# A change to a kernel

A Trainium2 kernel in Tile for eight cores. Each change is traced through the code before it is run; then its result is given, and at the end why.

## The inputs

From the reference program:

~~~python
kernel_name = 'mk_sandwich_d1_jaxref_r8_35c113'
~~~

The reference program's inputs, by name, type and shape, before any split over the cores:

~~~text
L0_attn_x: bfloat16 [2, 1024, 128]
L0_attn_Wq: bfloat16 [128, 128]
L0_attn_bq: bfloat16 [128]
L0_attn_Wk: bfloat16 [128, 128]
L0_attn_bk: bfloat16 [128]
L0_attn_Wv: bfloat16 [128, 128]
L0_attn_bv: bfloat16 [128]
L0_attn_Wo: bfloat16 [128, 128]
L0_attn_bo: bfloat16 [128]
L0_ffn_Wqkv: bfloat16 [6, 128, 3072]
L0_ffn_q_scale: bfloat16 [6, 64]
L0_ffn_k_scale: bfloat16 [6, 64]
L0_ffn_Wo: bfloat16 [6, 1024, 128]
L0_ffn_ln_g: bfloat16 [6, 128]
L0_ffn_ln_b: bfloat16 [6, 128]
L0_ffn_W1: bfloat16 [6, 128, 682]
L0_ffn_b1: bfloat16 [6, 682]
L0_ffn_W2: bfloat16 [6, 341, 128]
L0_ffn_b2: bfloat16 [6, 128]
~~~

## The kernel

This version passes the check below. Parts that the changes do not touch are left out, as marked.

~~~python
import numpy as np
import ml_dtypes
import concourse.bass as bass
import concourse.tile as tile
from concourse import mybir
BF = mybir.dt.bfloat16
F32 = mybir.dt.float32
I32 = mybir.dt.int32
A = mybir.AluOpType
AF = mybir.ActivationFunctionType
X = mybir.AxisListType.X
G = [list(range(8))]
DEPTH = 6
NEG = -1e30
def input_shard_spec():
    return {"L0_attn_x": (None, ("core_a", "core_b", "hbm"), None)}
def _consts():
    i = np.arange(32)[:, None]
    jj = np.arange(64)[None, :]
    ms = np.where((jj >= i) & (jj <= i + 32), 0.0, NEG)
    ms = np.tile(ms, (4, 1))
    ms0 = ms.copy()
# ... lines 23 to 31 left out
    for c in range(8):
        core[c, :, :64] = ms0 if c == 0 else ms
        core[c, :, 64:] = mt0 if c == 0 else mt
    p = np.arange(128)
    com = {}
    com["ident"] = np.eye(128)
    com["center"] = np.eye(128) - 1.0 / 128
    com["mean"] = np.full((128, 128), 1.0 / 128)
    com["idlo"] = np.eye(128) * (np.arange(128) < 64)
    com["idup"] = np.eye(128) * (np.arange(128) >= 64)
# ... lines 42 to 56 left out
    inv = 1.0 / 10000.0 ** (half / 64)
    fr = t[:, None] * inv[None]
    base = (half + 0.4 * 64) / (1.4 * 64)
    sc = base[None] ** ((t[:, None] - 512) / 16.0)
    cos, sin = np.cos(fr), np.sin(fr)
    cc = np.concatenate
    cos, sin = 256 * cos, 256 * sin
    rot = np.stack([
        8 * cc([cos * sc, cos * sc], 1), 8 * cc([-sin * sc, sin * sc], 1),
        cc([cos / sc, cos / sc], 1), cc([-sin / sc, sin / sc], 1)], 1)
    rot = rot.reshape(8, 128, 256).astype(np.float32)
    return core.astype(ml_dtypes.bfloat16), com, offs, rot
BIAS = {}
POOLW = ()
LAT = {"PE": .18, "ACT": .14, "DVE": .13, "POOL": .1, "SP": .1, "NOP": 0.0}
CLS = {"dq": 2, "tq": 3, "e": 2, "S": 4, "T": 4, "pt": 2, "O": 4, "sm": 3, "f": 2, "h": 4}
PAIR = ("S", "O")
NBANK, NPAIR = 7, 6
COLS = {"dq": 512, "tq": 64, "e": 64, "pt": 64, "ot": 64, "S": 24, "S0": 24, "F": 32, "O": 16, "tv": 512, "h": 384, "hb": 768, "wop0": 1024, "wop": 256, "f20": 200, "f2": 384, "f": 128, "var": 128}
class Unit:
    pass
class Graph:
    def __init__(self):
        self.units, self.wr, self.tid = [], {}, 0
    def unit(self, eng, dur, fn, r=(), w=(), alloc=(), free=(), cls=None, slots=0, tbl=None):
        un = Unit()
        un.eng, un.dur, un.fn, un.r, un.w, un.alloc, un.free, un.cls, un.slots, un.tbl = eng, dur, fn, list(r), list(w), list(alloc), list(free), cls, slots, tbl
        un.i = len(self.units)
        un.dummy, un.scale = False, 1
        un.tid, self.tid = self.tid, self.tid + 1
        self.units.append(un)
        for k in un.w:
            self.wr.setdefault(k, []).append(un)
        return un
    def schedule(self):
        for un in self.units:
            un.deps = [d for k in un.r for d in self.wr[k]]
# ... lines 94 to 110 left out
        for un in self.units:
            un.prio += 30.0 * (un.tbl == "P")
        for un in self.units:
            un.prio += BIAS.get(un.tid, 0.0)
        engs = ["PE", "ACT", "DVE", "POOL", "SP", "NOP"]
        free_at = {e: 0.0 for e in engs}
        ready = {e: [] for e in engs}
# ... lines 118 to 126 left out
        while n < len(self.units):
            best = None
            for e in engs:
                for un in ready[e]:
                    t = max(free_at[e] + (1.28 if un.tbl not in (None, "P", cur) else 0.0), un.rt)
                    pick = None
                    if un.alloc:
# ... lines 134 to 212 left out
def kernel(tc, ins, outs):
    nc = tc.nc
    v, s, g, te = nc.vector, nc.scalar, nc.gpsimd, nc.tensor
# ... lines 216 to 222 left out
    with st:
        cp = st.enter_context(tc.sbuf_pool(name="const", bufs=1))
# ... lines 225 to 228 left out
        def psum(b, nm, dt=F32, m=1):
            shape = [128, 512 if dt == F32 else 1024] if m == 1 else [128, 2, 512]
            return pa.tile(shape, dt, name=nm, tag=f"b{b}{m}", bufs=1, offset=2048 * b)
        def bank(name, dt=F32):
            turn[0] += 1
            return psum(turn[0] % 8, name, dt)
        small = bank
        xin = cp.tile([128, 2, 128], BF, name="xin")
        nc.sync.dma_start(out=xin[:], in_=ins["L0_attn_x"].rearrange("n p d -> p n d"))
        com = cp.tile([128, com_np.shape[1]], BF, name="com")
        nc.scalar.dma_start(out=com[:], in_=com_d[:, :])
        c_ = {k: com[:, o:o + n] for k, (o, n) in OFF.items()}
        wr = cp.tile([128, 4, 128], BF, name="wr")
        for n, nm in enumerate(["Wk", "Wv", "Wq", "Wo"]):
            nc.sync.dma_start(out=wr[:, n, :], in_=ins["L0_attn_" + nm][:, :])
        brow = cp.tile([128, 3, 128], BF, name="brow")
# ... lines 245 to 247 left out
        bq = cp.tile([128, 1], BF, name="bq")
        nc.sync.dma_start(out=bq[:], in_=ins["L0_attn_bq"][:].rearrange("(p o) -> p o", o=1))
        qs = cp.tile([128, 2, DEPTH, 64], BF, name="qs")
        nc.sync.dma_start(out=qs[:, 0], in_=ins["L0_ffn_q_scale"][:, :].rearrange("(o l) d -> o l d", o=1).to_broadcast([128, DEPTH, 64]))
        nc.sync.dma_start(out=qs[:, 1], in_=ins["L0_ffn_k_scale"][:, :].rearrange("(o l) d -> o l d", o=1).to_broadcast([128, DEPTH, 64]))
        wqkv = [cp.tile([128, 3072], BF, name=f"wqkv{i}") for i in range(3)]
        wo = [cp.tile([128, 8, 128], BF, name=f"wo{i}") for i in range(3)]
        w1 = [cp.tile([128, 2, 384], BF, name=f"w1_{i}") for i in range(3)]
        w2 = [cp.tile([128, 3, 128], BF, name=f"w2_{i}") for i in range(3)]
        lng = cp.tile([128, DEPTH], BF, name="lng")
        lnb = cp.tile([128, DEPTH], BF, name="lnb")
        bb = cp.tile([128, 384], BF, name="bb")
# ... lines 260 to 263 left out
        def load_a(l, j):
            nc.sync.dma_start(out=wqkv[l % 3][:, 1024 * j:1024 * j + 1024], in_=ins["L0_ffn_Wqkv"][l, :, 1024 * j:1024 * j + 1024])
        def load_o(l):
            nc.sync.dma_start(out=wo[l % 3][:], in_=ins["L0_ffn_Wo"][l].rearrange("(c p) d -> p c d", p=128))
        def load_f(l):
            nc.sync.dma_start(out=w1[l % 3][:, :, :341], in_=ins["L0_ffn_W1"][l].rearrange("p (h f) -> p h f", h=2))
            nc.sync.dma_start(out=w2[l % 3][:, 0:2, :], in_=ins["L0_ffn_W2"][l, 0:256].rearrange("(c p) d -> p c d", p=128))
            nc.sync.dma_start(out=w2[l % 3][:85, 2, :], in_=ins["L0_ffn_W2"][l, 256:341])
        pid_s = nc.sync.partition_id()
        core = cp.tile([128, 128], BF, name="core")
        nc.sync.dma_start(out=core[:], in_=core_d[bass.ds(pid_s, 1), :, :].rearrange("o p f -> p (o f)"))
        rot = cp.tile([128, 4, 64], F32, name="rot")
        nc.sync.dma_start(out=rot[:], in_=rot_d[bass.ds(pid_s, 1), :, :].rearrange("o p (f d) -> p (o f) d", f=4))
        for nm, t in (("ln_g", lng), ("ln_b", lnb)):
            nc.sync.dma_start(out=t[:], in_=ins["L0_ffn_" + nm][:, :].rearrange("l d -> d l"), allow_slow_non_contiguous=True)
        nc.sync.dma_start(out=bb[0:12, 0:341], in_=ins["L0_ffn_b1"][:, :].rearrange("l (h f) -> (l h) f", h=2))
        nc.sync.dma_start(out=bb[32:38, 0:128], in_=ins["L0_ffn_b2"][:, :])
        eps5 = cp.tile([128, 1], F32, name="eps5")
        v.memset(eps5[:], 1e-5)
        tiny = cp.tile([128, 1], F32, name="tiny")
        v.memset(tiny[:], 1e-30)
        row0 = c_["ident"][:, 0:1].to_broadcast([128, 128])
        evs = cp.tile([128, 8, 18], F32, name="evs")
        every = cp.tile([128, 8, 256], BF, name="every")
        eva = cp.tile([128, DEPTH, 2, 9, 1], BF, name="eva")
        evx = cp.tile([128, DEPTH, 2, 9, 1], BF, name="evx")
        evk = cp.tile([128, 2, 2, 9, 256], BF, name="evk")
        evh = cp.tile([128, DEPTH, 2, 9, 32], BF, name="evh")
        vt = [[cp.tile([128, 2, 8, 65], BF, name=f"vt{n}{i}") for i in range(2)] for n in range(2)]
        vp = [[cp.tile([128, 3, 8, 65], BF, name=f"vp{n}{i}") for i in range(2)] for n in range(2)]
        xbt = [[cp.tile([128, 161], BF, name=f"xb{n}{i}") for i in range(3)] for n in range(2)]
        vas = [cp.tile([128, 129], BF, name=f"va{n}") for n in range(2)]
        for t in vas:
            g.memset(t[:, 128:129], 1.0)
        for a in xbt:
            for t in a:
                g.memset(t[0:64, 160:161], 0.0)
                g.memset(t[64:128, 32:33], 0.0)
# ... lines 302 to 309 left out
        pid_v = v.partition_id()
        cc = st.enter_context(tc.collective(replica_groups=G, shared_outs=[t[:] for t in (evs, every, eva, evx, evk, evh)], sems=12 * DEPTH + 3))
        slot_of = {}
        def send(ev, src, key, pat="R p f -> S p R f"):
            slot_of[key] = cc.sems[len(slot_of)]
            return cc.remote_dma_broadcast_einops(ev, src, remote_sem=slot_of[key], repeat=pat)
        def arrive(ev, key, inc):
            cc.wait_inc(slot_of[key], inc, acquire=[ev])
        def rstd_tok(var, nm, w=2):
            t = wp.tile([128, w], F32, name=nm)
            s.activation(t[:], var, AF.Ln, bias=eps5[:])
            s.activation(t[:], t[:], AF.Exp, scale=-0.5)
            return t
        def ln_tok(src, dst, nm):
            mv = wp.tile([128, 2, 2], F32, name="mv")
            for n in range(2):
                bs = wp.tile([128, 6], F32, name="bs")
                v.bn_stats(bs[:], src(n))
                v.bn_aggr(mv[:, n], bs[:])
            r = rstd_tok(mv[:, :, 1], "rs" + nm)
            for n in range(2):
                v.tensor_scalar(dst(n), src(n), mv[:, n, 0:1], r[:, n:n + 1], A.subtract, A.mult)
        E_ = mybir.EngineType
        st.enter_context(tc.manual_schedule(engines={E_.PE, E_.Activation, E_.DVE, E_.Pool}))
        s.preload_act_table_set("natural_log_exp_and_others")
        xn = wp.tile([128, 2, 128], BF, name="xn")
        ln_tok(lambda n: xin[:, n, :], lambda n: xn[:, n, :], "a")
        wt = cp.tile([128, 4, 128], BF, name="wt")
        pt = small("pt", BF)
        for n in range(2):
            te.transpose(pt[:, n * 128:(n + 1) * 128], wr[:, n, :], c_["ident"])
        s.copy(wt[:, 0:2].rearrange("p a b -> p (a b)"), pt[:, :256])
        xnT = wp.tile([128, 256], BF, name="xnT")
        px = small("px", BF)
        for n in range(2):
            te.transpose(px[:, n * 128:(n + 1) * 128], xn[:, n, :], c_["ident"])
        v.tensor_copy(xnT[:], px[:, :256])
        kvs = wp.tile([128, 2, 9], F32, name="kvs")
        kv = [bank("kv") for _ in range(2)]
        kvp = [bank("kvp") for _ in range(2)]
        es = [wp.tile([128, 128], F32, name="phe") for _ in range(2)]
        rr = [wp.tile([128, 128], F32, name="phr") for _ in range(2)]
        pk = [wp.tile([128, 128], BF, name="pk") for _ in range(2)]
        kvm = [wp.tile([128, 8, 16], F32, name="kvm") for _ in range(2)]
        for n in range(2):
            te.matmul(kv[n][:, 0:256], row0, brow[:, 0:2, :].rearrange("o a b -> o (a b)"), start=True, stop=False)
            te.matmul(kv[n][:, 0:256], xnT[:, n * 128:(n + 1) * 128], wt[:, 0:2, :].rearrange("p a b -> p (a b)"), start=False, stop=True)
        for n in range(2):
            s.activation(es[n][:], kv[n][:, 0:128], AF.Exp)
            s.copy(vas[n][:, 0:128], kv[n][:, 128:256])
            v.tensor_scalar(rr[n][:], kv[n][:, 0:128], 0.0, None, A.max)
            v.scalar_tensor_tensor(pk[n][:], es[n][:], 1.0, rr[n][:], A.min, A.add)
            te.matmul(kvp[n][:, 0:129], pk[n][:], vas[n][:], start=True, stop=True)
        for n in range(2):
            v.tensor_tensor(kvm[n][:], kvp[n][:, 0:128].rearrange("p (h e) -> p e h", h=16), c_["bd"][:, None, :].to_broadcast([128, 8, 16]), A.mult)
            v.tensor_reduce(kvs[:, n, 0:8], kvm[n][:], X, A.add)
            s.copy(kvs[:, n, 8:9], kvp[n][:, 128:129])
        inc = send(evs[:], kvs[:].rearrange("p n f -> p (n f)"), "evs")
        arrive(evs[:], "evs", inc)
        pt2 = small("pt", BF)
        for n in range(2):
            te.transpose(pt2[:, n * 128:(n + 1) * 128], wr[:, 2 + n, :], c_["ident"])
        s.copy(wt[:, 2:4].rearrange("p a b -> p (a b)"), pt2[:, :256])
        bqf = cp.tile([128, 1], F32, name="bqf")
# ... lines 374 to 378 left out
        load_f(0)
        qp = small("qp")
        te.matmul(qp[:, 0:256], wt[:, 2, :], xnT[:], start=True, stop=True)
        e = wp.tile([128, 256], F32, name="phe2")
        r = wp.tile([128, 256], F32, name="phr2")
        phq = wp.tile([128, 256], BF, name="phq")
        s.activation(e[:], qp[:, 0:256], AF.Exp, bias=bqf[:])
        v.tensor_scalar(r[:], qp[:, 0:256], bqf[:], 0.0, A.add, A.max)
        v.scalar_tensor_tensor(phq[:], e[:], 1.0, r[:], A.min, A.add)
        tab = cp.tile([128, 4, DEPTH, 64], BF, name="tab")
        for l0, l1 in ((0, 1), (1, DEPTH)):
            for f in range(4):
                q_ = qs[:, f // 2, l0:l1].rearrange("p l (b d) -> p l b d", b=2)
                if f % 2:
                    q_ = q_[:, :, ::-1]
                g.tensor_tensor(tab[:, f, l0:l1].rearrange("p l (b d) -> p l b d", b=2), rot[:, f][:, None, :].to_broadcast([128, l1 - l0, 64]).rearrange("p l (b d) -> p l b d", b=2), q_, A.mult)
        lngf = cp.tile([128, DEPTH], F32, name="lngf")
        v.tensor_copy(lngf[:], lng[:])
        kvt = wp.tile([128, 2, 9], F32, name="kvt")
        v.tensor_reduce(kvt[:].rearrange("p n f -> p (n f)"), evs[:].rearrange("p r f -> p f r"), X, A.add)
        kbd, zbd = [], []
        for n in range(2):
            k_ = wp.tile([128, 16, 8], BF, name="kbd")
            v.tensor_tensor(k_[:], kvt[:, n, None, 0:8].to_broadcast([128, 16, 8]), c_["bd"][:, :, None].to_broadcast([128, 16, 8]), A.mult)
            z_ = wp.tile([128, 16], BF, name="zbd")
            s.mul(z_[:], c_["bd"], kvt[:, n, 8:9])
            kbd.append(k_)
            zbd.append(z_)
        x1 = cp.tile([128, 2, 128], F32, name="x1")
        lat = wp.tile([128, 2, 128], F32, name="lat")
        aos = [bank("ao"), bank("ao")]
        lo2 = bank("lo")[:, 0:288].rearrange("p (n f) -> p n f", n=2)
        lob = wp.tile([128, 2, 128], BF, name="lob")
        for n in range(2):
            te.matmul(aos[n][:, 0:128], row0, brow[:, 2, :], start=True, stop=False)
        for n in range(2):
            te.matmul(lo2[:, n, 0:128], phq[:, n * 128:(n + 1) * 128], kbd[n][:].rearrange("p a b -> p (a b)"), start=True, stop=True)
            te.matmul(lo2[:, n, 128:144], phq[:, n * 128:(n + 1) * 128], zbd[n][:], start=True, stop=True)
        nr = wp.tile([128, 2, 16], F32, name="nr")
        v.tensor_scalar(nr[:], lo2[:, :, 128:144], 1e-6, None, A.add)
        v.reciprocal(nr[:], nr[:])
        v.tensor_tensor(lob[:].rearrange("p n (h e) -> p n h e", h=16), lo2[:, :, 0:128].rearrange("p n (h e) -> p n h e", h=16), nr[:, :, :, None].to_broadcast([128, 2, 16, 8]), A.mult)
        pt = small("pt", BF)
        for n in range(2):
            te.transpose(pt[:, n * 128:(n + 1) * 128], lob[:, n, :], c_["ident"])
        lot = wp.tile([128, 2, 128], BF, name="lot")
        v.tensor_copy(lot[:].rearrange("p a b -> p (a b)"), pt[:, 0:256])
        for n in (1, 0):
            te.matmul(aos[n][:, 0:128], lot[:, n, :], wt[:, 3, :], start=False, stop=True)
        mvs = wp.tile([128, 4, 2], F32, name="mvs")
        rsd = wp.tile([128, 4], F32, name="rsd")
        x0 = wp.tile([128, 2, 128], BF, name="x0")
        def stat(src, k):
            bs = wp.tile([128, 6], F32, name="bs2", bufs=4)
            v.bn_stats(bs[:], src)
            v.bn_aggr(mvs[:, k], bs[:])
            s.activation(rsd[:, k:k + 1], mvs[:, k, 1:2], AF.Ln, bias=eps5[:])
            s.activation(rsd[:, k:k + 1], rsd[:, k:k + 1], AF.Exp, scale=-0.5)
        def norm(dst, src, k):
            v.tensor_scalar(dst, src, mvs[:, k, 0:1], rsd[:, k:k + 1], A.subtract, A.mult)
        stat(aos[1][:, 0:128], 1)
        stat(aos[0][:, 0:128], 0)
        norm(lat[:, 1], aos[1][:, 0:128], 1)
        v.tensor_tensor(x1[:, 1], lat[:, 1], xin[:, 1], A.add)
        stat(x1[:, 1], 3)
        norm(lat[:, 0], aos[0][:, 0:128], 0)
        v.tensor_tensor(x1[:, 0], lat[:, 0], xin[:, 0], A.add)
        norm(x0[:, 1], x1[:, 1], 3)
        stat(x1[:, 0], 2)
        x1p = cp.tile([128, 2, 128], F32, name="x1p")
# ... lines 449 to 451 left out
        XF = [cp.tile([128, 161], BF, name=f"XF{n}") for n in range(2)]
        def lo_(t):
            return t[0:64, 32:160]
        def up_(t):
            return t[64:128, 32:160] if any(t is y for y in XF) else t[64:128, 33:161]
        def op_(t):
            return t[:, 32:160]
        for n in (1, 0):
            if n == 0:
                norm(x0[:, 0], x1[:, 0], 2)
            pt = small("ptf", BF)
            te.transpose(pt[:, 0:128], x0[:, n, :], c_["ident"])
            v.tensor_copy(up_(xbt[n][0]), pt[64:128, 0:128])
            s.copy(lo_(xbt[n][0]), pt[0:64, 0:128])
        G_ = Graph()
        TT, TS = v.tensor_tensor, v.tensor_scalar
        wt_ = {}
        def W_(key, shape, dt, name, bufs):
            if key not in wt_:
                wt_[key] = wp.tile(shape, dt, name=name, bufs=bufs)
            return wt_[key]
        xbs = {}
        def X_(l, st, n):
            if (l, st) == (DEPTH, "a"):
                return XF[n]
            return xbt[n][(2 * l + (st == "b")) % 3]
        pm = {}
        GR = ((0, 4), (4, 8))
        def layer(l):
            wl = [[("la", l, j)] if l else [] for j in range(3)]
            wb, wf = ([("lo", l)], [("lw", l)]) if l else ([], [])
            G_.tid = 100
            W, wo_, w1_, w2_ = wqkv[l % 3], wo[l % 3], w1[l % 3], w2[l % 3]
            u = G_.unit
            last = l == DEPTH - 1
            def tile_(n):
                N = (l, n)
                vt_, vp_ = vt[n][l % 2], vp[n][l % 2]
                QT = lambda: W_(("qT", N), [128, 8, 128], BF, f"qT{n}", 2)
                KT = lambda: W_(("kT", N), [128, 8, 160], BF, f"kT{n}", 2)
                xa = lambda: op_(X_(l, "a", n))
                xd = [("x", l, "a", n), ("xh", l, "a", n)]
                def norms(hf):
                    K = (l, n, hf)
                    for i in range(2):
                        def f(bk, i=i):
                            d = pm["dq", K, i] = psum(bk[0], "dq")
                            for c in range(4):
                                cc = hf * 8 + i * 4 + c
                                te.matmul(d[:, c * 128:(c + 1) * 128], W[:, cc * 128:(cc + 1) * 128], xa(), start=True, stop=True)
                        u("PE", .22, f, r=xd + wl[hf], w=[("dq", K, i)], alloc=[("dq", K, i)], cls="dq", slots=8)
                        def f(bk, i=i):
                            sq = W_(("sq", K, i), [128, 4, 128], BF, f"sq{n}", 4)
                            s.activation(sq[:].rearrange("p a b -> p (a b)"), pm["dq", K, i][:], AF.Square, scale=256.0)
                        u("ACT", .48, f, r=[("dq", K, i)], w=[("sq", K)], free=[("dq", K, i)])
                    def f(bk):
                        ss = pm["ss", K] = psum(bk[0], "ss")
                        for c in range(8):
                            te.matmul(ss[:, 2 * c:2 * c + 2], wt_["sq", K, c // 4][:, c % 4], c_["two"], start=True, stop=True)
                    u("PE", .35, f, r=[("sq", K)], w=[("ss", K)], alloc=[("ss", K)], cls="sm", slots=16)
                    def f(bk):
                        y = W_(("y", K), [128, 16], F32, f"y{n}{hf}", 2)
                        s.activation(y[:], pm["ss", K][:, 0:16], AF.Ln, bias=tiny[:])
                    u("ACT", .18, f, r=[("ss", K)], w=[("y1", K)], free=[("ss", K)], tbl="E")
                    def f(bk):
                        s.activation(wt_["y", K][:], wt_["y", K][:], AF.Exp, scale=-0.5)
                    u("ACT", .11, f, r=[("y1", K)], w=[("y", K)], tbl="E")
                def rope(hf, gi):
                    K = (l, n, hf)
                    R = (l, n, hf, gi)
                    c0, c1 = GR[gi]
                    m = c1 - c0
                    h = 2 * m
                    TA, TB = tab[:, 2 * hf, l], tab[:, 2 * hf + 1, l]
                    def f(bk):
                        t = pm["tq", R] = psum(bk[0], "tq")
                        o = hf * 1024 + c0 * 128
                        te.matmul(t[:, 0:m * 128], xa(), W[:, o:o + m * 128], start=True, stop=True)
                    u("PE", .04 + .055 * m, f, r=xd + wl[hf], w=[("tq", R)], alloc=[("tq", R)], cls="tq", slots=2)
                    def f(bk):
                        qn = W_(("qn", R), [128, 8, 64], BF, "qn", 5)
                        v.scalar_tensor_tensor(qn[:, 0:h], wt_["y", K][:, 2 * c0:2 * c1, None].to_broadcast([128, h, 64]), 1e12 / 256.0, pm["tq", R][:, 0:h * 64].rearrange("p (h d) -> p h d", h=h), A.min, A.mult)
                    u("DVE", .06 + .133 * m, f, r=[("tq", R), ("y", K)], w=[("qn", R)], free=[("tq", R)])
                    def f(bk):
                        uu = W_(("u", R), [128, 8, 64], BF, "u", 5)
                        TT(uu[:, 0:h], wt_["qn", R][:, 0:h], TA[:, None, :].to_broadcast([128, h, 64]), A.mult)
                    u("DVE", .06 + .067 * m, f, r=[("qn", R)], w=[("u", R)])
                    def f(bk):
                        w = W_(("w", R), [128, 8, 64], BF, "w", 5)
                        (g.tensor_tensor if hf == 0 else TT)(w[:, 0:h].rearrange("p h (b d) -> p h b d", b=2), wt_["qn", R][:, 0:h].rearrange("p h (b d) -> p h b d", b=2)[:, :, ::-1], TB[:, None, :].to_broadcast([128, h, 64]).rearrange("p h (b d) -> p h b d", b=2), A.mult)
                    if hf == 0:
                        u("POOL", .07 + .29 * m, f, r=[("qn", R)], w=[("w", R)])
                    else:
                        u("DVE", .06 + .067 * m, f, r=[("qn", R)], w=[("w", R)])
                    if False:
                        def f(bk):
                            a = W_(("a", R), [128, 8, 64], BF, "a", 4)
                            g.tensor_tensor(a[:, 0:h], wt_["u", R][:, 0:h], wt_["w", R][:, 0:h], A.add)
                        u("POOL", .07 + .29 * m, f, r=[("u", R), ("w", R)], w=[("a", R)])
                        def f(bk):
                            e = pm["e", R] = psum(bk[0], "e", BF)
                            af = wt_["a", R][:].rearrange("p h d -> p (h d)")
                            for c in range(m):
                                te.transpose(e[:, c * 128:(c + 1) * 128], af[:, c * 128:(c + 1) * 128], c_["ident"])
                        u("PE", .066 * m, f, r=[("a", R)], w=[("e", R)], alloc=[("e", R)], cls="e", slots=2 * m)
                    else:
                        def f(bk):
                            e = pm["e", R] = psum(bk[0], "e")
                            uf, wf = wt_["u", R][:].rearrange("p h d -> p (h d)"), wt_["w", R][:].rearrange("p h d -> p (h d)")
                            for c in range(m):
                                te.matmul(e[:, c * 128:(c + 1) * 128], uf[:, c * 128:(c + 1) * 128], c_["ident"], start=True, stop=False)
                                te.matmul(e[:, c * 128:(c + 1) * 128], wf[:, c * 128:(c + 1) * 128], c_["ident"], start=False, stop=True)
                        u("PE", .125 * m, f, r=[("u", R), ("w", R)], w=[("e", R)], alloc=[("e", R)], cls="e", slots=4 * m)
                    def f(bk):
                        dst = QT()[:, c0:c1] if hf == 0 else KT()[:, c0:c1, 32:160]
                        s.copy(dst, pm["e", R][:, 0:m * 128].rearrange("p (c t) -> p c t", c=m))
# ... lines 568 to 570 left out
                        def f(bk, k=k):
                            t = pm["tv", N, k] = psum(bk[0], "tv")
                            te.matmul(t[:], xa(), W[:, 2048 + k * 512:2048 + (k + 1) * 512], start=True, stop=True)
                        u("PE", .27, f, r=xd + wl[2], w=[("tv", N, k)], alloc=[("tv", N, k)], cls="tq", slots=2)
                        def f(bk, k=k):
                            s.copy(vt_[:, :, 4 * k:4 * k + 4, 0:64], pm["tv", N, k][:].rearrange("p (c r d) -> p r c d", c=4, r=2))
                        u("ACT", .48, f, r=[("tv", N, k)], w=[("v", N)], free=[("tv", N, k)])
                    def f(bk):
                        t = pm["tw", N] = psum(bk[0], "tw")
                        Wr = W[:, 2048:3072].rearrange("p (c r d) -> p r c d", c=8, r=2)
                        for r in range(2):
                            te.matmul(t[64 * r:64 * r + 64, :].rearrange("p (c d) -> p c d", c=8), X_(l, "a", n)[:, 0:64], Wr[:, r], start=True, stop=True, skip_group_check=True)
                    u("PE", .48, f, r=xd + wl[2] + [("xw", l, n)], w=[("tw", N)], alloc=[("tw", N)], cls="tq", slots=4)
                    def f(bk):
                        s.copy(vp_[:, 0, :, 0:64], pm["tw", N][:].rearrange("p (c d) -> p c d", c=8))
                    u("ACT", .48, f, r=[("tw", N)], w=[("vh", N)], free=[("tw", N)])
                    def f(bk):
                        for d0, d1, sl, s0, r in ((0, 64, 1, 32, 0), (64, 128, 1, 32, 1), (0, 64, 2, 64, 0), (64, 128, 2, 0, 1)):
                            nc.sync.dma_start(out=vp_[d0:d1, sl], in_=vt_[s0:s0 + d1 - d0, r])
                    u("SP", .8, f, r=[("v", N)], w=[("vp0", N)])
                    u("NOP", 2.0, None, r=[("vp0", N)], w=[("vp", N)])
                def vv(r, w, c):
                    R = slice(64 * r, 64 * r + 64)
                    if (r, w) in ((0, 1), (1, 3)):
                        return vt_[R, r, c]
                    return vp_[R, {0: 0, 2: 1}.get(w, 2), c]
# ... lines 597 to 601 left out
                def ksend(gi):
                    c0, c1 = GR[gi]
                    m = c1 - c0
                    def f(bk):
                        ks = W_(("ksend", N), [128, 8, 32], BF, f"ksend{n}", 2)
                        g.tensor_copy(ks[:, c0:c1], KT()[:, c0:c1, 128:160])
                    u("POOL", .07 + .035 * m, f, r=[("qk", (l, n, 1, gi))], w=[("ks", N)])
                for gi in range(2):
                    ksend(gi)
                def f(bk):
                    inc = send(evk[:, l % 2, n, 1:9], wt_["ksend", N][:].rearrange("p a b -> p (a b)"), ("k", N))
                    arrive(evk[:, l % 2, n, 1:9], ("k", N), inc)
# ... lines 614 to 616 left out
                def f(bk):
                    v.tensor_copy(KT()[:, :, 0:32], evk[:, l % 2, n, bass.ds(pid_v, 1), :].rearrange("p o (a b) -> p (o a) b", b=32))
                u("DVE", .2, f, r=[("evk", N)], w=[("kh", N)])
                vee()
                def att(gi):
# ... lines 622 to 624 left out
                    MS, MT = core[:, 0:64], core[:, 64:128]
                    def f(bk):
                        qT, kT = QT(), KT()
                        S = pm["S", Ng] = psum(bk[0], "S", m=2)
                        for r in range(2):
                            te.matmul(S[:, r, 0:m * 64].rearrange("p (c k) -> p c k", c=m), c_["ident"], MS[:, None, :].to_broadcast([128, m, 64]), start=True, stop=True)
                        for c in range(m):
                            for w in range(1, 4):
                                for r in range(2):
                                    o = 32 * w
                                    te.matmul(S[32 * w:32 * w + 32, r, c * 64:c * 64 + 64], qT[64 * r:64 * r + 64, c0 + c, o:o + 32], kT[64 * r:64 * r + 64, c0 + c, o:o + 64], start=False, stop=True, skip_group_check=True)
                    u("PE", .10 + .12 * m, f, r=[("qk", (l, n, 0, gi)), ("qk", (l, n, 1, gi))], w=[("S0", Ng)], alloc=[("S", Ng)], cls="S", slots=4 + 12 * m)
                    def f(bk):
                        qT, kT, S = QT(), KT(), pm["S", Ng]
                        for c in range(m):
                            for r in range(2):
                                te.matmul(S[0:32, r, c * 64:c * 64 + 64], qT[64 * r:64 * r + 64, c0 + c, 0:32], kT[64 * r:64 * r + 64, c0 + c, 0:64], start=False, stop=True, skip_group_check=True)
                    u("PE", .02 + .05 * m, f, r=[("S0", Ng), ("kh", N)], w=[("S", Ng)], slots=4 * m)
                    def f(bk):
                        mp = W_(("mp", Ng), [128, 2, 4], BF, "mp", 4)
                        v.tensor_reduce(mp[:, :, 0:m], pm["S", Ng][:, :, 0:m * 64].rearrange("p r (c k) -> p r c k", c=m), X, A.max, negate=True)
                    u("DVE", .06 + .134 * m, f, r=[("S", Ng)], w=[("mp", Ng)])
                    def f(bk):
                        for r in range(2):
                            te.matmul(pm["S", Ng][:, r, 0:m * 64].rearrange("p (c k) -> p c k", c=m), c_["ident"], wt_["mp", Ng][:, r, 0:m, None].to_broadcast([128, m, 64]), start=False, stop=True, skip_group_check=True)
                    u("PE", .03 + .06 * m, f, r=[("mp", Ng)], w=[("F", Ng)], slots=4)
                    def f(bk):
                        P_ = W_(("P", Ng), [128, 4, 2, 64], BF, "P", 4)
                        s.activation(P_[:, 0:m].rearrange("p c r k -> p r c k"), pm["S", Ng][:, :, 0:m * 64].rearrange("p r (c k) -> p r c k", c=m), AF.Exp)
                    u("ACT", .05 + .107 * m, f, r=[("F", Ng)], w=[("P", Ng)], free=[("S", Ng)], tbl="E")
                    def f(bk):
                        pt = pm["pt", Ng] = psum(bk[0], "ptp", BF)
                        for c in range(m):
                            te.transpose(pt[:, c * 128:(c + 1) * 128], wt_["P", Ng][:, c].rearrange("p r k -> p (r k)"), c_["ident"])
                    u("PE", .066 * m, f, r=[("P", Ng)], w=[("pt", Ng)], alloc=[("pt", Ng)], cls="pt", slots=2 * m)
                    def f(bk):
                        PT = W_(("PT", Ng), [128, 4, 128], BF, "PT", 4)
                        (s.copy if pte == "ACT" else v.tensor_copy)(PT[:, 0:m].rearrange("p c t -> p (c t)"), pm["pt", Ng][:, 0:m * 128])
                    pte = "DVE"
                    u(pte, .05 + .071 * m, f, r=[("pt", Ng)], w=[("PT", Ng)], free=[("pt", Ng)])
                    def f(bk):
                        O = pm["O", Ng] = psum(bk[0], "O", m=2)
                        PT = wt_["PT", Ng]
                        for c in range(m):
                            for w in range(4):
                                for r in range(2):
                                    te.matmul(O[32 * w:32 * w + 32, r, c * 65:c * 65 + 65], PT[64 * r:64 * r + 64, c, 32 * w:32 * w + 32], vv(r, w, c0 + c), start=(c == 0), stop=True, skip_group_check=True)
                    u("PE", .16 * m, f, r=[("PT", Ng), ("v", N), ("vp", N), ("vh", N)], w=[("O", Ng)], alloc=[("O", Ng)], cls="O", slots=16 * m)
                    def f(bk):
                        rd = W_(("rd", Ng), [128, 2, 4, 1], F32, "rd", 4)
                        v.reciprocal(rd[:, :, 0:m], pm["O", Ng][:, :, 0:m * 65].rearrange("p r (c d) -> p r c d", d=65)[:, :, :, 64:65])
                    u("DVE", .1, f, r=[("O", Ng)], w=[("rd", Ng)])
                    def f(bk):
                        On = W_(("On", Ng), [128, 4, 2, 64], BF, "On", 4)
                        TT(On[:, 0:m].rearrange("p c r d -> p r c d"), pm["O", Ng][:, :, 0:m * 65].rearrange("p r (c d) -> p r c d", d=65)[:, :, :, 0:64], wt_["rd", Ng][:, :, 0:m].to_broadcast([128, 2, m, 64]), A.mult)
                    u("DVE", .06 + m * .134, f, r=[("rd", Ng)], w=[("On", Ng)], free=[("O", Ng)])
                    def f(bk):
                        ot = pm["ot", Ng] = psum(bk[0], "ot", BF)
                        On = wt_["On", Ng][:].rearrange("p c r d -> p (c r d)")
                        for c in range(m):
                            te.transpose(ot[:, c * 128:(c + 1) * 128], On[:, c * 128:(c + 1) * 128], c_["ident"])
                    u("PE", .066 * m, f, r=[("On", Ng)], w=[("ot", Ng)], alloc=[("ot", Ng)], cls="e", slots=2 * m)
                    def f(bk):
                        OT = W_(("OT", Ng), [128, 4, 128], BF, "OT", 4)
                        (s.copy if ote == "ACT" else v.tensor_copy)(OT[:, 0:m].rearrange("p c t -> p (c t)"), pm["ot", Ng][:, 0:m * 128])
                    ote = "DVE" if gi == 1 else "ACT"
                    u(ote, .05 + m * (.107 if ote == "ACT" else .071), f, r=[("ot", Ng)], w=[("OT", Ng)], free=[("ot", Ng)])
                for gi in range(2):
                    att(gi)
                def f(bk):
                    wop = pm["wop", N] = psum(bk[0], "wop")
                    x = X_(l, "a", n)
                    te.matmul(wop[:, 0:128], c_["idlo"], x[:, 32:160], start=True, stop=False)
                    te.matmul(wop[:, 0:128], c_["idup"], x[:, 33:161], start=False, stop=False)
                    for c in range(4):
                        te.matmul(wop[:, 0:128], wo_[:, c, :], wt_["OT", (l, n, c // 4)][:, c % 4, :], start=False, stop=False)
                u("PE", .37, f, r=xd + wb + [("OT", (l, n, 0))], w=[("wop0", N)], alloc=[("wop", N)], cls="sm", slots=12)
                def f(bk):
                    for c in range(4, 8):
                        te.matmul(pm["wop", N][:, 0:128], wo_[:, c, :], wt_["OT", (l, n, c // 4)][:, c % 4, :], start=False, stop=(c == 7))
                u("PE", .26, f, r=[("wop0", N), ("OT", (l, n, 1))], w=[("wop", N)], slots=8)
                def put(src, c0, st, l2, key, bkey):
                    def f(bk):
                        v.tensor_copy(up_(X_(l2, st, n)), pm[key][64:128, c0:c0 + 128])
                    u("DVE", .2, f, r=[key], w=[("x", l2, st, n), ("xu", l2, st, n)])
                    def f(bk):
                        s.copy(lo_(X_(l2, st, n)), pm[key][0:64, c0:c0 + 128])
                    u("ACT", .16, f, r=[key, ("xu", l2, st, n)], w=[("x", l2, st, n)], free=[bkey])
                put(None, 0, "b", l, ("wop", N), ("wop", N))
                halo("b", l, n)
                def f(bk):
                    ff = pm["f", N] = psum(bk[0], "f")
                    te.matmul(ff[:, 0:128], c_["center"], op_(X_(l, "b", n)), start=True, stop=True)
                u("PE", .07, f, r=[("x", l, "b", n), ("xh", l, "b", n)], w=[("f", N)], alloc=[("f", N)], cls="f", slots=2)
                def f(bk):
                    xsq = W_(("xsq", N), [128, 128], BF, "xsq", 2)
                    s.activation(xsq[:], pm["f", N][:, 0:128], AF.Square)
                u("ACT", .16, f, r=[("f", N)], w=[("xsq", N)])
                def f(bk):
                    te.matmul(pm["f", N][:, 128:256], c_["mean"], wt_["xsq", N][:], start=True, stop=True)
                u("PE", .07, f, r=[("xsq", N)], w=[("var", N)], slots=2)
                def f(bk):
                    rs = W_(("rs", N), [128, 128], F32, "rsf", 2)
                    s.activation(rs[:], pm["f", N][:, 128:256], AF.Ln, bias=eps5[:])
                u("ACT", .25, f, r=[("var", N)], w=[("rs0", N)], tbl="E")
                def f(bk):
                    s.activation(wt_["rs", N][:], wt_["rs", N][:], AF.Exp, scale=-0.5)
                u("ACT", .20, f, r=[("rs0", N)], w=[("rs", N)], tbl="E")
                def f(bk):
                    xn = W_(("xn", N), [128, 128], BF, "xnf", 2)
                    v.scalar_tensor_tensor(xn[:], pm["f", N][:, 0:128], lngf[:, l:l + 1], wt_["rs", N][:], A.mult, A.mult)
                u("DVE", .26, f, r=[("rs", N)], w=[("xn", N)], free=[("f", N)])
                for i in (1, 0):
                    def f(bk, i=i):
                        hh = pm["h", N, i] = psum(bk[0], "h")
                        for c in range(3):
                            te.matmul(hh[:, c * 128:(c + 1) * 128], bb[:, c * 128:(c + 1) * 128], c_["ident"][:, 2 * l + i:2 * l + i + 1].to_broadcast([128, 128]), start=(c == 0), stop=False, skip_group_check=True)
                            te.matmul(hh[:, c * 128:(c + 1) * 128], w1_[:, i, c * 128:(c + 1) * 128], lnb[:, l:l + 1].to_broadcast([128, 128]), start=False, stop=False, skip_group_check=True)
                    u("PE", .40, f, r=[("f", N)] + wf, w=[("hb", N, i)], alloc=[("h", N, i)], cls="h", slots=12)
                for i in (1, 0):
                    def f(bk, i=i):
                        for c in range(3):
                            te.matmul(pm["h", N, i][:, c * 128:(c + 1) * 128], w1_[:, i, c * 128:(c + 1) * 128], wt_["xn", N][:], start=False, stop=True, skip_group_check=True)
                    u("PE", .20, f, r=[("xn", N), ("hb", N, i)], w=[("h", N, i)], slots=6)
                def f(bk):
                    ge = W_(("ge", N), [128, 384], BF, "ge", 2)
                    s.activation(ge[:], pm["h", N, 1][:, 0:384], AF.Gelu)
                u("ACT", .37, f, r=[("h", N, 1)], w=[("ge", N)], free=[("h", N, 1)], tbl="G")
                u("ACT", 1.28, None, r=[("ge", N)], w=[("pre", N)], tbl="P")
                def f(bk):
                    pr = W_(("pr", N), [128, 384], BF, "pr", 2)
                    TT(pr[:], pm["h", N, 0][:, 0:384], wt_["ge", N][:], A.mult)
                u("DVE", .47, f, r=[("ge", N), ("h", N, 0)], w=[("pr", N)], free=[("h", N, 0)])
                def f(bk):
                    f2 = pm["f2", N] = psum(bk[0], "f2")
                    x = X_(l, "b", n)
                    te.matmul(f2[:, 0:128], c_["idlo"], x[:, 32:160], start=True, stop=False)
                    te.matmul(f2[:, 0:128], c_["idup"], x[:, 33:161], start=False, stop=False)
                    te.matmul(f2[:, 0:128], bb[:, 0:128], c_["ident"][:, 32 + l:33 + l].to_broadcast([128, 128]), start=False, stop=False)
                u("PE", .2, f, r=[("x", l, "b", n), ("xh", l, "b", n)], w=[("f20", N)], alloc=[("f2", N)], cls="sm", slots=6)
                def f(bk):
                    for c in range(3):
                        te.matmul(pm["f2", N][:, 0:128], w2_[:, c, :], wt_["pr", N][:, c * 128:(c + 1) * 128], start=False, stop=(c == 2))
                u("PE", .2, f, r=[("pr", N), ("f20", N)], w=[("f2", N)], slots=6)
                put(None, 0, "a", l + 1, ("f2", N), ("f2", N))
                if not last:
                    halo("a", l + 1, n)
            tile_(1)
            tile_(0)
        def halo(st, l, n):
            u = G_.unit
            K = ("halo", l, st, n)
            ev = eva if st == "a" else evx
            def f(bk):
                inc = send(ev[64:128, l, n, 1:9], X_(l, st, n)[64:128, 160:161], K)
                arrive(ev[64:128, l, n, 1:9], K, inc)
            u("POOL", .30, f, r=[("xu", l, st, n)], w=[(K, 0)])
            u("SP", .01, None, r=[(K, 0)], w=[(K, 1)])
            u("NOP", .2, None, r=[(K, 1)], w=[K])
            def f(bk):
                v.tensor_copy(X_(l, st, n)[64:128, 32:33], ev[64:128, l, n, bass.ds(pid_v, 1), :].rearrange("p o f -> p (o f)"))
            u("DVE", .07, f, r=[K], w=[("xh", l, st, n)])
            if st == "b":
                return
            def f(bk):
                inc = send(evh[:, l, n, 1:9], X_(l, st, n)[:, 128:160], ("w", K))
                arrive(evh[:, l, n, 1:9], ("w", K), inc)
            u("POOL", .30, f, r=[("x", l, st, n), (K, 0)], w=[("xw0", l, n)])
            u("SP", .18, None, r=[("xw0", l, n)], w=[("xw2", l, n)])
            u("NOP", .7, None, r=[("xw2", l, n)], w=[("xw1", l, n)])
            def f(bk):
                v.tensor_copy(X_(l, st, n)[:, 0:32], evh[:, l, n, bass.ds(pid_v, 1), :].rearrange("p o f -> p (o f)"))
            u("DVE", .07, f, r=[("xw1", l, n)], w=[("xw", l, n)])
        def loads(l):
            u = G_.unit
# ... lines 800 to 810 left out
        def fin():
            u = G_.unit
            K = ("fin",)
            half = {1: 0, 0: 1}
            def tr(n):
                def f(bk):
                    if n == 1:
                        pm[K] = psum(bk[0], "fin")
                    m = half[n]
                    for j in range(2):
                        te.matmul(pm[K][64 * m:64 * m + 64, j * 128:(j + 1) * 128], XF[n][:, 32 + j:160:2], c_["ident"], start=True, stop=True, skip_group_check=True)
                return f
            u("PE", .15, tr(1), r=[("x", DEPTH, "a", 1)], w=[("fin", 0)], alloc=[K], cls="f", slots=4)
            u("PE", .15, tr(0), r=[("x", DEPTH, "a", 0), ("fin", 0)], w=[("fin", 1)], slots=4)
            def f(bk):
                bs = wt_["fbs"] = wp.tile([128, 2, 6], F32, name="fbs")
                mv = wt_["fmv"] = wp.tile([128, 2, 2], F32, name="fmv")
                for j in range(2):
                    v.bn_stats(bs[:, j], pm[K][:, j * 128:(j + 1) * 128])
                    v.bn_aggr(mv[:, j], bs[:, j])
            u("DVE", .7, f, r=[("fin", 1)], w=[("fin", 2)])
            def f(bk):
                t = wt_["frs"] = wp.tile([128, 2], F32, name="frs")
                s.activation(t[:], wt_["fmv"][:, :, 1], AF.Ln, bias=eps5[:])
                s.activation(t[:], t[:], AF.Exp, scale=-0.5)
            u("ACT", .4, f, r=[("fin", 2)], w=[("fin", 3)], tbl="E")
            def f(bk):
                fs = wp.tile([128, 2, 128], F32, name="fs")
                ob = wt_["ob"] = wp.tile([128, 2, 128], BF, name="ob")
                for j in range(2):
                    TS(fs[:, j], pm[K][:, j * 128:(j + 1) * 128], wt_["fmv"][:, j, 0:1], wt_["frs"][:, j:j + 1], A.subtract, A.mult)
                TT(ob[:], fs[:], x1p[:], A.add)
            u("DVE", .9, f, r=[("fin", 3)], w=[("fin", 4)], free=[K])
            def f(bk):
                inc = send(every[:], wt_["ob"][:].rearrange("p a b -> p (a b)"), K)
                arrive(every[:], K, inc)
            u("POOL", .35, f, r=[("fin", 4)], w=[("fin", 5)])
            def f(bk):
                for n, eng in ((1, nc.sync), (0, nc.scalar)):
                    m = half[n]
                    eng.dma_start(out=out[n].rearrange("(r p t) d -> p r (t d)", r=8, t=2), in_=every[64 * m:64 * m + 64])
# ... lines 852 to 873 left out
~~~

## The check

Each version is built for the chip and then run in the instruction-level simulator with its race detector on. The run must end, and the outputs must be finite and agree with the reference within bounds. A version can fail by a data race, a semaphore race, a deadlock, NaN or inf, wrong values, a read of memory that it has not written, or a refusal by the build. The simulator fills memory that was never written with NaN and refuses most reads of bytes that still belong to an earlier tile. Tile gives a tile its slot at its first write; tiles of one tag take their slots in the order in which the code first writes them, while other ready work may be reordered; a deadlock over slots is found when the kernel is built. The race detector takes semaphore waits and drains, with what follows from them, as order. Queue order serves between TensorE's matmuls and transposes, except in the row-tile case below; on another engine it does not order a compute instruction's write after an earlier compute instruction's read, whatever the distance. It also counts as data races, when nothing orders them, two engines on one PSUM bank and 32-partition quadrant, reads included; two matmuls from different row tiles of one tiling mode into one bank and quadrant; and two Pool instructions in which different Q7 cores both read or both write the same 16 partitions, the cores being counted from each operand's start partition. A wait on an engine's compute instruction covers its earlier compute instructions. Most reads of SBUF or PSUM bytes last written under another tensor's name are refused, padding included.

## Change 1, to the kernel above

~~~diff
--- before.py
+++ after.py
@@ -72,7 +72,7 @@
 CLS = {"dq": 2, "tq": 3, "e": 2, "S": 4, "T": 4, "pt": 2, "O": 4, "sm": 3, "f": 2, "h": 4}
 PAIR = ("S", "O")
 NBANK, NPAIR = 7, 6
-COLS = {"dq": 512, "tq": 64, "e": 64, "pt": 64, "ot": 64, "S": 24, "S0": 24, "F": 32, "O": 16, "tv": 512, "h": 384, "hb": 768, "wop0": 1024, "wop": 256, "f20": 200, "f2": 384, "f": 128, "var": 128}
+COLS = {"dq": 512, "tq": 64, "e": 64, "pt": 64, "ot": 64, "S": 24, "S0": 24, "F": 32, "O": 16, "tv": 512, "h": 384, "hb": 384, "wop0": 1024, "wop": 256, "f20": 200, "f2": 384, "f": 128, "var": 128}
 class Unit:
     pass
 class Graph:
@@ -394,6 +394,8 @@
                 g.tensor_tensor(tab[:, f, l0:l1].rearrange("p l (b d) -> p l b d", b=2), rot[:, f][:, None, :].to_broadcast([128, l1 - l0, 64]).rearrange("p l (b d) -> p l b d", b=2), q_, A.mult)
         lngf = cp.tile([128, DEPTH], F32, name="lngf")
         v.tensor_copy(lngf[:], lng[:])
+        lnbf = cp.tile([128, DEPTH], F32, name="lnbf")
+        v.tensor_copy(lnbf[:], lnb[:])
         kvt = wp.tile([128, 2, 9], F32, name="kvt")
         v.tensor_reduce(kvt[:].rearrange("p n f -> p (n f)"), evs[:].rearrange("p r f -> p f r"), X, A.add)
         kbd, zbd = [], []
@@ -491,6 +493,8 @@
                 KT = lambda: W_(("kT", N), [128, 8, 160], BF, f"kT{n}", 2)
                 xa = lambda: op_(X_(l, "a", n))
                 xd = [("x", l, "a", n), ("xh", l, "a", n)]
+                def sqe(hf, i):
+                    return "DVE" if (hf, i) == (1, 1) else "ACT"
                 def norms(hf):
                     K = (l, n, hf)
                     for i in range(2):
@@ -502,8 +506,11 @@
                         u("PE", .22, f, r=xd + wl[hf], w=[("dq", K, i)], alloc=[("dq", K, i)], cls="dq", slots=8)
                         def f(bk, i=i):
                             sq = W_(("sq", K, i), [128, 4, 128], BF, f"sq{n}", 4)
-                            s.activation(sq[:].rearrange("p a b -> p (a b)"), pm["dq", K, i][:], AF.Square, scale=256.0)
-                        u("ACT", .48, f, r=[("dq", K, i)], w=[("sq", K)], free=[("dq", K, i)])
+                            if sqe(hf, i) == "ACT":
+                                s.activation(sq[:].rearrange("p a b -> p (a b)"), pm["dq", K, i][:], AF.Square, scale=256.0)
+                            else:
+                                v.scalar_tensor_tensor(sq[:].rearrange("p a b -> p (a b)"), pm["dq", K, i][:], 65536.0, pm["dq", K, i][:], A.mult, A.mult)
+                        u(sqe(hf, i), .48 if sqe(hf, i) == "ACT" else .6, f, r=[("dq", K, i)], w=[("sq", K)], free=[("dq", K, i)])
                     def f(bk):
                         ss = pm["ss", K] = psum(bk[0], "ss")
                         for c in range(8):
@@ -714,33 +721,34 @@
                 halo("b", l, n)
                 def f(bk):
                     ff = pm["f", N] = psum(bk[0], "f")
-                    te.matmul(ff[:, 0:128], c_["center"], op_(X_(l, "b", n)), start=True, stop=True)
+                    te.matmul(ff[:, 0:128], op_(X_(l, "b", n)), c_["ident"], start=True, stop=True)
                 u("PE", .07, f, r=[("x", l, "b", n), ("xh", l, "b", n)], w=[("f", N)], alloc=[("f", N)], cls="f", slots=2)
                 def f(bk):
-                    xsq = W_(("xsq", N), [128, 128], BF, "xsq", 2)
-                    s.activation(xsq[:], pm["f", N][:, 0:128], AF.Square)
-                u("ACT", .16, f, r=[("f", N)], w=[("xsq", N)])
-                def f(bk):
-                    te.matmul(pm["f", N][:, 128:256], c_["mean"], wt_["xsq", N][:], start=True, stop=True)
-                u("PE", .07, f, r=[("xsq", N)], w=[("var", N)], slots=2)
-                def f(bk):
-                    rs = W_(("rs", N), [128, 128], F32, "rsf", 2)
-                    s.activation(rs[:], pm["f", N][:, 128:256], AF.Ln, bias=eps5[:])
-                u("ACT", .25, f, r=[("var", N)], w=[("rs0", N)], tbl="E")
-                def f(bk):
-                    s.activation(wt_["rs", N][:], wt_["rs", N][:], AF.Exp, scale=-0.5)
-                u("ACT", .20, f, r=[("rs0", N)], w=[("rs", N)], tbl="E")
-                def f(bk):
-                    xn = W_(("xn", N), [128, 128], BF, "xnf", 2)
-                    v.scalar_tensor_tensor(xn[:], pm["f", N][:, 0:128], lngf[:, l:l + 1], wt_["rs", N][:], A.mult, A.mult)
-                u("DVE", .26, f, r=[("rs", N)], w=[("xn", N)], free=[("f", N)])
+                    bs = W_(("bn", N), [128, 8], F32, "bnf", 4)
+                    v.bn_stats(bs[:, 0:6], pm["f", N][:, 0:128])
+                    v.bn_aggr(bs[:, 6:8], bs[:, 0:6])
+                u("DVE", .35, f, r=[("f", N)], w=[("bn", N)])
+                def f(bk):
+                    rs = W_(("rs", N), [128, 1], F32, "rsf", 4)
+                    g.tensor_scalar(rs[:], wt_["bn", N][:, 7:8], 1e-5, -0.5, A.add, A.pow)
+                u("POOL", .15, f, r=[("bn", N)], w=[("rs", N)])
+                def f(bk):
+                    xt = W_(("xt", N), [128, 128], BF, "xtf", 4)
+                    TS(xt[:], pm["f", N][:, 0:128], wt_["bn", N][:, 6:7], wt_["rs", N][:], A.subtract, A.mult)
+                u("DVE", .2, f, r=[("rs", N)], w=[("xt", N)])
+                def f(bk):
+                    te.matmul(pm["f", N][:, 128:256], wt_["xt", N][:], c_["ident"], start=True, stop=True)
+                u("PE", .07, f, r=[("xt", N)], w=[("var", N)], slots=2)
+                def f(bk):
+                    xn = W_(("xn", N), [128, 128], BF, "xnf", 4)
+                    TS(xn[:], pm["f", N][:, 128:256], lngf[:, l:l + 1], lnbf[:, l:l + 1], A.mult, A.add)
+                u("DVE", .2, f, r=[("var", N)], w=[("xn", N)], free=[("f", N)])
                 for i in (1, 0):
                     def f(bk, i=i):
                         hh = pm["h", N, i] = psum(bk[0], "h")
                         for c in range(3):
                             te.matmul(hh[:, c * 128:(c + 1) * 128], bb[:, c * 128:(c + 1) * 128], c_["ident"][:, 2 * l + i:2 * l + i + 1].to_broadcast([128, 128]), start=(c == 0), stop=False, skip_group_check=True)
-                            te.matmul(hh[:, c * 128:(c + 1) * 128], w1_[:, i, c * 128:(c + 1) * 128], lnb[:, l:l + 1].to_broadcast([128, 128]), start=False, stop=False, skip_group_check=True)
-                    u("PE", .40, f, r=[("f", N)] + wf, w=[("hb", N, i)], alloc=[("h", N, i)], cls="h", slots=12)
+                    u("PE", .20, f, r=[("f", N)] + wf, w=[("hb", N, i)], alloc=[("h", N, i)], cls="h", slots=6)
                 for i in (1, 0):
                     def f(bk, i=i):
                         for c in range(3):
~~~

### Trace

1. The hunks, in order.
 - `COLS["hb"]` goes from 768 to 384. It is a scheduler estimate and touches no memory.
 - `lnbf`, `[128, DEPTH]` F32 in pool `cp`, is filled by a VectorE copy of `lnb`.
 - `sqe(hf, i)` selects VectorE for (1, 1).
 - That square becomes `scalar_tensor_tensor` on the `dq` PSUM bank, writing `sq`. The unit's engine and duration follow.
 - The LayerNorm before the FFN is rewritten. `f` columns 0:128 become token-major. New tags are `bnf` and `xtf` (4 slots each), `rsf` becomes `[128, 1]` with 4 slots, and `xnf` goes to 4 slots. `xsq` and its units disappear.
 - `hb` drops its `lnb` matmuls, with slots 12 to 6 and duration .40 to .20.

2. `hb` slots: the loop `for c in range(3)` now issues one matmul per trip, so 3 matmuls in place of 6. 3 × 128 = 384 columns agrees with the new `COLS` entry. 12 to 6 keeps two slots per matmul, the ratio the sibling unit uses (`slots=6` for three). The consumer of `COLS` is in the partly left-out `schedule`. The keys written by the new PE units, `f` and `var`, are still in the table. This closes.

3. `lnbf`: who writes `lnb` before the copy? `for nm, t in (("ln_g", lng), ("ln_b", lnb))` loads all 128 partitions and six columns of each, earlier in the program. `v.tensor_copy(lnbf[:], lnb[:])` reads exactly that region, and the wait is generated from the tile dependency. `lnbf[:, l:l + 1]` for l = 0, 3, 5 stays within six columns. Its data is 24 bytes per partition. Closed by the DMA line.

4. LayerNorm algebra: is the new form equal? `te.matmul(ff[:, 0:128], op_(X_(l, "b", n)), c_["ident"], ...)` computes lhsT.T @ I, so partition = token and column = feature. Both operands are BF `[128, 128]`. `bn_stats` over 128 columns then gives a per-token mean and variance, and `bn_aggr` puts them in columns 6 and 7 of `bs`. Pool computes (var + 1e-5)^-0.5 from column 7. `TS(xt[:], ..., A.subtract, A.mult)` normalises per token. `te.matmul(pm["f", N][:, 128:256], wt_["xt", N][:], c_["ident"], ...)` transposes back to feature-major, and `TS(xn[:], ..., A.mult, A.add)` applies g and b per feature partition. The old code added W1ᵀ·lnb inside `hb`; now b enters through `xn`, so W1ᵀ(g·x̂ + b) is unchanged. The `start=(c == 0)` bias matmul remains first in `h`. The values close.

5. PSUM bits in `f`: the second matmul has `start=True` on columns 128:256 of the same bank. Does it destroy columns 0:128? The Trainium skill (PSUM) states that `first_mm` clears bits over the bank, not data. Nothing accumulates afterwards and columns 0:128 are no longer needed. The order is closed by `r=[("xt", N)]`: `xt` was read from `f` by VectorE before the transpose exists. `free=[("f", N)]` moves to the last `xn` unit, after both reads, so the bank is not given away early.

6. The new Pool op: `g.tensor_scalar(rs[:], wt_["bn", N][:, 7:8], 1e-5, -0.5, A.add, A.pow)`. Its input and output are SBUF, so the PSUM ban on Pool does not apply. Both operands start at partition 0, so each Q7 core reads and writes its own 16 partitions. Its neighbours, `ksend` copies and `w` multiplies, also sit on partition 0 starts, and the halo sends are not its producers. Column 7 has a writer, `bn_aggr(bs[:, 6:8])`, under the same tile. The Trainium skill does not say whether Pool accepts `pow`; that stays a small uncertainty.

7. Slots and dropped keys: `W_` makes one tile per key, and keys carry (l, n), two per layer. With 4 slots the first reuse is two layers later, say (2, 1) over (0, 1). Layer 2 of a stream depends through x on its own layer 0, so the last reader of each slot is already an ancestor. `rs` now holds 4 bytes in place of 512, `xsq` goes, and `xt` adds 4 × 256 bytes, so space hardly moves. Printed readers of `("xsq", N)` and `("rs0", N)` are all removed in the same hunk. No printed unit is left waiting for a missing key.

8. The VectorE square. The trip hf = 1, i = 1 runs `v.scalar_tensor_tensor(sq[...], pm["dq", K, i][:], 65536.0, pm["dq", K, i][:], A.mult, A.mult)`. Arithmetically it is 65536·d·d, equal to Square(256·d). Shapes are `[128, 512]` on each side, and the bank is freed by the same unit. `free` and the dependency on `("dq", K, i)` are correct.

9. Are the operands legal? `pm["dq", K, i] = psum(bk[0], "dq")` is an F32 PSUM tile, and it is passed as both tensor inputs. The Trainium skill (PSUM) says a VectorE instruction may take at most one tensor input from PSUM, and that given two the second is read as zeros with no error. Pointer scalars are exempt, but the third operand here is a tensor, and the middle one is an immediate. Other VectorE lines show one PSUM input each: `qn` takes `y` from SBUF and `tq` from PSUM, `On` takes `O` and `rd`, `kvm` takes `kvp` and `c_["bd"]`. So this form is new.

10. Does the shared address help? The rule counts tensor inputs and the skill names no exemption for identical patterns. The site is met in layer 0 for n = 1, on every schedule.

11. If the build let it through with the stated semantics: `sq` for i = 1 would be zero, so `ss` columns 8 to 15 would be zero. Then `y` = exp(-0.5·ln(1e-30)) = 1e15, clamped by `A.min` to 1e12/256, about 3.9e9. The keys of heads 8 to 15 would be scaled by that, and attention would be badly wrong though possibly finite. A simulator that reads both operands faithfully would give the right square instead.

12. Weighing. The LayerNorm rewrite, the new scalar and the slot counts close. The one fault on every schedule is the two-PSUM-input VectorE instruction. It breaks a stated operand rule at a fixed place, so a builder that enforces operand rules would stop before any run. Wrong values are the second form, and a pass requires that neither builder nor simulator hold the rule. The forecast is a refusal by the build, with real uncertainty over enforcement.

Verdict before the run: the build refuses it (chance of passing: 36 in 100).

### Result

The version was refused by the build.

~~~text
AssertionError: scalar_tensor_tensor: in0 and in1 cannot both be in PSUM; an instruction reads at most one non-scalar input from PSUM (copy one to SBUF first)
~~~

## Trying a fix

Step 9 found it: in the message, `in0` and `in1` of `scalar_tensor_tensor` are both `pm["dq", K, i][:]`, one F32 PSUM bank. The repair can bring one operand through SBUF; `sq` can hold that copy, keeping the square on VectorE without another tile.

~~~diff
--- before.py
+++ after.py
@@ -510,5 +510,6 @@
                                 s.activation(sq[:].rearrange("p a b -> p (a b)"), pm["dq", K, i][:], AF.Square, scale=256.0)
                             else:
-                                v.scalar_tensor_tensor(sq[:].rearrange("p a b -> p (a b)"), pm["dq", K, i][:], 65536.0, pm["dq", K, i][:], A.mult, A.mult)
+                                v.tensor_copy(sq[:].rearrange("p a b -> p (a b)"), pm["dq", K, i][:])
+                                v.scalar_tensor_tensor(sq[:].rearrange("p a b -> p (a b)"), sq[:].rearrange("p a b -> p (a b)"), 65536.0, pm["dq", K, i][:], A.mult, A.mult)
                         u(sqe(hf, i), .48 if sqe(hf, i) == "ACT" else .6, f, r=[("dq", K, i)], w=[("sq", K)], free=[("dq", K, i)])
                     def f(bk):
~~~

The multiply now has one PSUM input, and its BF input and output are the same `sq` bytes, element for element. No space is added, and Tile orders the copy before the multiply. Both finish within the unit that frees `dq`. Rounding one factor to bf16 costs little beside the bf16 square. The remaining risk is a fault hidden until now: Pool's `A.pow`, or the rewritten LayerNorm under the value bounds. Chance of passing: 78 in 100.

The patched version was refused by the build.

~~~text
AssertionError: tensor_scalar on nc.gpsimd: op0=add and op1=pow must each be one of bypass, add, subtract, mult, max, min, is_equal, is_gt, is_ge, is_le, is_lt, the Pool engine's TENSOR_SCALAR op set (neuron-cc: NCC_IXCG966 "Instruction engine check failed (Pool)"; a bit-vector op pair is a Vector-engine-only form there, NCC_IBIR766). not_equal and the bit-vector ops run on nc.vector.tensor_scalar; divide, pow, mod and abs_max on neither engine's tensor_scalar
~~~

### A second try, on top of the first

The first fault is gone: the build no longer names `scalar_tensor_tensor` and now shows another fault that it hid. `g.tensor_scalar(rs[:], ..., 1e-5, -0.5, A.add, A.pow)`, new with the LayerNorm rewrite, passes op0=add and op1=pow. The message lists the ops Pool accepts; add is there, pow is not, and it says that pow runs on neither engine's `tensor_scalar`. Step 6 left this open. Moving the line to VectorE would therefore not help. The repair must supply (var + 1e-5)^-0.5 per token from column 7. ScalarE's Ln with bias `eps5`, then Exp with scale -0.5, gives exactly that, as `stat` and the replaced lines did. The unit's engine must follow, with `tbl="E"` for the table set. No other printed line uses `A.pow`.

~~~diff
--- before.py
+++ after.py
@@ -732,6 +732,7 @@
                 def f(bk):
                     rs = W_(("rs", N), [128, 1], F32, "rsf", 4)
-                    g.tensor_scalar(rs[:], wt_["bn", N][:, 7:8], 1e-5, -0.5, A.add, A.pow)
-                u("POOL", .15, f, r=[("bn", N)], w=[("rs", N)])
+                    s.activation(rs[:], wt_["bn", N][:, 7:8], AF.Ln, bias=eps5[:])
+                    s.activation(rs[:], rs[:], AF.Exp, scale=-0.5)
+                u("ACT", .3, f, r=[("bn", N)], w=[("rs", N)], tbl="E")
                 def f(bk):
                     xt = W_(("xt", N), [128, 128], BF, "xtf", 4)
~~~

Both activations use forms printed elsewhere in the kernel, on SBUF operands of shape `[128, 1]`, and `eps5` is filled early. The keys stay `bn` to `rs`, so the graph keeps its edges and no space is added. The new risk is the altered ScalarE order with its Gelu table switches, which the left-out scheduler places. Value bounds with the bf16 `xt` and the copied square are still untested, as no run has begun yet. Chance of passing: 82 in 100.

The patched version passed the check.

The run confirms that neither refusal remains and that values, races and waits pass; it did not test the hunks singly, and the patched version was not run on a chip. The patch cures both faults. The (1, 1) square stays on VectorE, at the price of a copy and one factor rounded to bf16. The reciprocal root leaves Pool for two ScalarE activations, so that part of the change is given up.

## Why change 1 failed

The deciding rule is in the message and in the Trainium skill's page on PSUM: a VectorE instruction takes at most one tensor input from PSUM. Two inputs that are one tile count as two. Before the change, the square was a ScalarE `activation` with `AF.Square`, which has one tensor input.

The second refusal has a rule of its own, also in its message: an engine's `tensor_scalar` takes only the ops in its set, and `pow` is in neither engine's. Before the change, the root was a ScalarE Ln followed by Exp, with no `pow` at all.

On a chip. The build refuses this version, so no program exists and nothing reaches a chip.

The trace in hindsight. The forecast of a refusal was right, and steps 9 and 10 decided it. The 65536 = 256 · 256 of step 8, and the `ss` columns 8 to 15 and the 1e12/256 (about 3.9e9) of step 11, recount correctly.

One detail of step 5 is false: `free=[("f", N)]` does not move, since it was on the `xn` unit before the change too; the step's conclusion holds.

The first result settles whether the builder enforces the PSUM rule, which step 12 left open. The first try's result settles step 6's doubt about `A.pow`: it was a second fault, hidden by the first. Step 12 is therefore false where it says that the LayerNorm rewrite closes and calls the PSUM inputs the one fault on every schedule. The 36 in 100 rested on that reading and was too high, since even a builder without the PSUM rule would have refused the kernel.

Step 2 rested in part on the left-out `schedule`; the patched version passed with its new estimates. Step 11's values were not run.

To carry over. Count the tensor inputs of a VectorE instruction that lie in PSUM, pointer scalars and the inputs of the `MATCH_VALUE_LOAD` + `FIND_INDEX_8` and `MATCH_VALUE_LOAD` + `MATCH_REPLACE_8` pairs aside: at most one is allowed, and the same tile given twice counts as two, as when a ScalarE `Square` of a PSUM tile becomes a product of the tile with itself. When arithmetic moves to another engine, check each op against that engine's set too: `pow` is in neither engine's `tensor_scalar`.
